# A change to a kernel

A Trainium2 kernel in raw Bass. Each change is traced through the code before it is run; then its result is given, and at the end why.

## The kernel

This version passes the check below.

~~~python
from contextlib import ExitStack
import concourse.bass as bass
from concourse import mybir
P = 128
ALU = mybir.AluOpType
ACT = mybir.ActivationFunctionType
F32 = mybir.dt.float32
F32R = mybir.dt.float32r
F16 = mybir.dt.float16
I32 = mybir.dt.int32
def dlrm_tower(nc, x, ids, tables, w_top1, b_top1, w_top2, b_top2, w_top3, out):
    batch, dim = x.shape
    n_tables = len(tables)
    feats = n_tables + 1
    hidden1, hidden2 = w_top2.shape
    pairs = feats * (feats - 1) // 2
    assert dim == P and feats <= 32 and w_top1.shape[0] == 2 * dim + pairs
    HALVES = 2
    UNITS = 2
    TILES = HALVES * UNITS
    UNIT = HALVES * P
    BLOCK = TILES * P
    BLOCKS = batch // BLOCK
    LANES = 4
    SLOT = P // LANES
    GCOLS = feats - 1
    QUADS = P // LANES
    FILL = 4
    GR_BANKS = QUADS // FILL
    COL_BANKS = -(-GCOLS // FILL)
    PAIR_CHUNKS = 3
    PCH = pairs // PAIR_CHUNKS
    assert PCH * PAIR_CHUNKS == pairs and PCH <= P
    N1, N2 = hidden1 // P, hidden2 // P
    pair_at = [g * feats - g * (g + 1) // 2 for g in range(GCOLS)]
    HOT = 6
    hot = sorted(sorted(range(n_tables), key=lambda f: (tables[f].shape[0], -f))[:HOT])
    cold = [f for f in range(n_tables) if f not in hot]
    DUOS = HOT // 2
    VOCAB = tables[hot[0]].shape[0]
    CHUNKS = -(-VOCAB // P)
    VP = VOCAB // CHUNKS
    assert VP * CHUNKS == VOCAB and VOCAB <= 2048 and all(tables[f].shape[0] == VOCAB for f in hot)
    in_rows = [0] + [f + 1 for f in cold]
    ROW_BANKS = -(-len(in_rows) // FILL)
    TP = DUOS + HALVES * ROW_BANKS
    ROWS_AT = (2 * DUOS, 2 * DUOS + ROW_BANKS)
    IDS_AT = DUOS - TP
    GR = HALVES * GR_BANKS
    gathers = [[k for k in range(FILL * b, min(FILL * b + FILL, len(in_rows))) if k > 0] for b in range(ROW_BANKS)]
    GATHERED = [16 * len(group) for group in gathers]
    PT = COL_BANKS + PAIR_CHUNKS
    MM = N1 + N2 + 1
    RING = 4
    AHEAD = RING - 1
    STEPS = DUOS * CHUNKS
    assert HOT % 2 == 0 and UNITS * TP % 2 == 0 and GR % 2 == 0 and STEPS % RING == 0 and AHEAD < CHUNKS
    GROWS = (LANES - 1) * SLOT + feats - 1
    def plan(first, last, u):
        steps = []
        def some(of, n=1):
            for _ in range(min(n, len(of))):
                steps.append(of.pop(0))
        gram0, gram1 = ([("gram", h, k) for k in range(GR_BANKS)] for h in range(HALVES))
        rows0, rows1 = ([("rows", h, k) for k in range(ROW_BANKS)] for h in range(HALVES))
        columns = [("columns", k, 0) for k in range(COL_BANKS)]
        packed_pairs = [("pairs", c, 0) for c in range(PAIR_CHUNKS)]
        if last:
            with_x = [("open1", n, 0) for n in range(N1)]
            with_pairs = [("more1", n, c) for c in range(PAIR_CHUNKS) for n in range(N1)]
            some(rows1)
            some(gram0, 2)
            some(rows1)
            steps.append(("commit", 0, 0))
            while rows1:
                some(gram0, 3)
                some(with_x)
                some(rows1)
            some(gram1, GR_BANKS)
            some(columns, COL_BANKS)
            some(packed_pairs, PAIR_CHUNKS)
            some(with_pairs, len(with_pairs))
            assert not (gram0 or with_x)
            return steps + [("wide2", c, 0) for c in range(N1)] + [("wide3", 0, 0)]
        hots = [("hot", d, c) for d in range(DUOS) for c in range(CHUNKS)]
        ids_ = [("ids", d, 0) for d in range(DUOS)]
        mlp = [("layer1", n, 0) for n in range(N1)] + [("layer2", n, 0) for n in range(N2)]
        mlp += [("weigh3", 0, 0), ("layer3", 0, 0)]
        if first or u == 0:
            mlp = packed_pairs = []
        if first or u == 1:
            columns = []
        if first and u == 0:
            gram0 = gram1 = rows1 = []
        steps.append(("lead", 0, 0))
        for s in range(GR_BANKS):
            some(packed_pairs)
            some(hots, -(-(len(hots) - ROW_BANKS) // (GR_BANKS - s)))
            some(gram0)
            if s % 2 == 1 and not packed_pairs:
                some(mlp)
        for s in range(ROW_BANKS):
            some(rows1)
            some(hots)
            if s == ROW_BANKS // 2:
                some(mlp)
        some(ids_)
        for s in range(GR_BANKS):
            some(gram1)
            if s == 0 and u == 0 and not first:
                steps.append(("commit", 0, 0))
            some(ids_)
            if s % 2 == 1:
                some(mlp)
            if u == 1 and not first and s >= 2:
                some(rows0)
        if first and u == 1:
            steps.append(("split_w1", 0, 0))
        while columns:
            some(rows0)
            some(columns)
        some(rows0, len(rows0))
        assert not (hots or mlp or packed_pairs or ids_ or gram0 or gram1 or rows1)
        return steps
    def runs(features):
        found, at = [], 0
        while at < len(features):
            n = 1
            while at + n < len(features) and features[at + n] - features[at + n - 1] == features[at + min(1, n)] - features[at]:
                n += 1
            found.append((at, features[at], features[at + 1] - features[at] if n > 1 else 1, n))
            at += n
        return found
    with ExitStack() as ctx:
        def sb(name, shape, dt=F32):
            return ctx.enter_context(nc.sbuf_tensor(name, shape, dt))
        def banks(name):
            return [ctx.enter_context(nc.psum_tensor(f"{name}{s}", [P, 512], F32)) for s in range(2)]
        def sem(name):
            return ctx.enter_context(nc.semaphore(name))
        index_both = sb("index", [P, HALVES, n_tables], I32)
        index = [index_both[:, s, :] for s in range(HALVES)]
        hot_all = sb("hot_all", [P, batch // P + 2 * HALVES, HOT], F16)
        hot_ids = [sb(f"hot_ids{s}", [P, HALVES, HOT], F16) for s in range(UNITS)]
        ids_cols = sb("ids_cols", [P, DUOS, 2 * UNIT], F16)
        onehot = sb("onehot", [P, RING, 2 * UNIT], F32R)
        high = sb("high", [P, HOT, CHUNKS, P], F32R)
        low = sb("low", [P, HOT, CHUNKS, P], F32R)
        rows = [sb(f"rows{s}", [P, len(in_rows), P]) for s in range(HALVES)]
        feat = sb("feat", [P, TILES, P, SLOT])
        x_high = sb("x_high", [P, BLOCK], F32R)
        x_low = sb("x_low", [P, BLOCK], F32R)
        gram = sb("gram", [P, GCOLS, P])
        packed = sb("packed", [P, LANES, pairs])
        pair_high = sb("pair_high", [P, PAIR_CHUNKS, BLOCK], F32R)
        pair_low = sb("pair_low", [P, PAIR_CHUNKS, BLOCK], F32R)
        h1 = sb("h1", [P, N1, BLOCK])
        h2 = packed[:].rearrange("q j p -> q (j p)")[:, 0:N2 * BLOCK].rearrange("p (c b) -> p c b", c=N2)
        w1x_high = sb("w1x_high", [P, hidden1], F32R)
        w1x_low = sb("w1x_low", [P, hidden1], F32R)
        w1p_high = sb("w1p_high", [P, PAIR_CHUNKS, hidden1], F32R)
        w1p_low = sb("w1p_low", [P, PAIR_CHUNKS, hidden1], F32R)
        w2 = sb("w2", [P, N1, hidden2])
        y = h1[0:1, 0, :]
        small = sb("small", [P, N2 + N1 + N2 + CHUNKS])
        w3, b1, b2 = small[:, 0:N2], small[:, N2:N2 + N1], small[:, N2 + N1:2 * N2 + N1]
        ones = feat[:, 0, 0, feats:feats + 1]
        row_of = small[:, 2 * N2 + N1:]
        ident = sb("ident", [P, P])
        ident16 = sb("ident16", [P, P], F16)
        raw = [h1[:, 2 * s:2 * s + 2, :].rearrange("p n b -> p (n b)").rearrange("p (c d) -> p c d", d=P)
               for s in range(2)]
        w1p = h1[:, 0:PAIR_CHUNKS, 0:hidden1]
        spare = packed[:].rearrange("q j p -> q (j p)")
        all_index = spare[:, 0:batch // P * n_tables].bitcast(I32).rearrange("p (t f) -> p t f", f=n_tables)
        row_of_int = spare[:, batch // P * n_tables:batch // P * n_tables + CHUNKS].bitcast(I32)
        w1x, w1x_again = spare[:, 0:hidden1], spare[:, hidden1:2 * hidden1]
        tp = banks("tp")
        ht = banks("ht")
        gr = banks("gr")
        cm = banks("cm")
        wide = ht + cm
        weights_landed = sem("weights_landed")
        raw_landed = [sem(f"raw_landed{s}") for s in range(2)]
        high_ready = sem("high_ready")
        low_ready = sem("low_ready")
        w1x_summed = sem("w1x_summed")
        w1_ready = sem("w1_ready")
        ident16_ready = sem("ident16_ready")
        ident_zeroed = sem("ident_zeroed")
        ident_ready = sem("ident_ready")
        row_of_made = sem("row_of_made")
        row_of_ready = sem("row_of_ready")
        feat_padded = sem("feat_padded")
        index_landed = [sem(f"index_landed{s}") for s in range(HALVES)]
        all_index_landed = sem("all_index_landed")
        hot_all_ready = sem("hot_all_ready")
        pair_high_ready = sem("pair_high_ready")
        w1_landed = sem("w1_landed")
        w1_high_ready = sem("w1_high_ready")
        x_high_ready = sem("x_high_ready")
        x_landed = [sem(f"x_landed{s}") for s in range(HALVES)]
        rows_landed = [[sem(f"rows_landed{s}_{k}") for k in range(ROW_BANKS)] for s in range(HALVES)]
        hot_ids_ready = sem("hot_ids_ready")
        tp_full = sem("tp_full")
        tp_taken = sem("tp_taken")
        onehot_ready = sem("onehot_ready")
        onehot_used = sem("onehot_used")
        ht_taken = sem("ht_taken")
        gr_full = sem("gr_full")
        gr0_taken = sem("gr0_taken")
        gr1_taken = sem("gr1_taken")
        pt_full = sem("pt_full")
        pt_taken = sem("pt_taken")
        weighed = sem("weighed")
        mm_full = sem("mm_full")
        mm_taken = sem("mm_taken")
        tile_begun = sem("tile_begun")
        x_committed = sem("x_committed")
        y_stored = sem("y_stored")
        WEIGHTS = 16 * 4
        W1 = 16 * 3
        block = ctx.enter_context(nc.Block())
        def peeled(eng, body):
            body(0)
            with eng.Fori(1, BLOCKS) as i:
                body(i)
            body(BLOCKS)
        def pt(i):
            return tp + gr if isinstance(i, int) and i == BLOCKS - 1 else cm
        def first(i):
            return isinstance(i, int) and i == 0
        def last(i):
            return isinstance(i, int) and i == BLOCKS
        @block.sync
        def _(sp):
            def load_unit(i, u):
                n = UNITS * i + u
                start = i * BLOCK + u * UNIT
                for h in range(HALVES):
                    if not (first(i) and u == 0):
                        sp.wait_ge(tp_full, TP * (n - 1) + ROWS_AT[h] + ROW_BANKS)
                    sp.dma_start(index[h], ids[bass.ds(start + h * P, P), :]).then_inc(index_landed[h], 16)
                    sp.dma_start(rows[h][:, 0, :], x[bass.ds(start + h * P, P), :]).then_inc(x_landed[h], 16)
            def load_raw(t):
                s = t % 2
                if t >= 2:
                    sp.wait_ge(low_ready, t - 1)
                sp.dma_start(raw[s][0:VP], tables[hot[t]].rearrange("(p c) d -> p c d", c=CHUNKS)) \
                    .then_inc(raw_landed[s], 16)
            def load_w1():
                sp.wait_ge(low_ready, HOT)
                sp.dma_start(w1p[0:PCH], w_top1[P:P + pairs, :].rearrange("(c p) n -> p c n", p=PCH)) \
                    .then_inc(w1_landed, 16)
                sp.wait_ge(hot_all_ready, 1)
                sp.dma_start(w1x, w_top1[0:P, :]).then_inc(w1_landed, 16)
                sp.dma_start(w1x_again, w_top1[P + pairs:2 * P + pairs, :]).then_inc(w1_landed, 16)
            def load_weights():
                sp.dma_start(w2[:], w_top2.rearrange("(c p) n -> p c n", p=P)).then_inc(weights_landed, 16)
                with nc.allow_non_contiguous_dma(reason="a few hundred words, once"):
                    sp.dma_start(w3, w_top3.rearrange("(c p) o -> p (c o)", p=P)).then_inc(weights_landed, 16)
                    sp.dma_start(b1, b_top1.rearrange("(c p) -> p c", p=P)).then_inc(weights_landed, 16)
                    sp.dma_start(b2, b_top2.rearrange("(c p) -> p c", p=P)).then_inc(weights_landed, 16)
            def body(i):
                if last(i):
                    return
                for u in range(UNITS):
                    load_unit(i, u)
                    if first(i) and u == 0:
                        for t in range(HOT):
                            load_raw(t)
                            if t == 1:
                                load_weights()
                        load_w1()
            peeled(sp, body)
        @block.gpsimd
        def _(pool):
            def constants():
                nc.gpsimd.memset(ident[:], 0.0).then_inc(ident_zeroed, 1)
                pool.wait_ge(ident_zeroed, 1)
                nc.gpsimd.affine_select(out=ident[:], in_=ident[:], compare_op=ALU.not_equal, fill=1.0, base=0,
                                        pattern=[[-1, P]], channel_multiplier=1).then_inc(ident_ready, 1)
                nc.gpsimd.iota(row_of_int, pattern=[[1, CHUNKS]], base=0, channel_multiplier=CHUNKS) \
                    .then_inc(row_of_made, 1)
            def body(i):
                if first(i):
                    constants()
                if last(i):
                    return
                for u in range(UNITS):
                    n = UNITS * i + u
                    for h in range(HALVES):
                        pool.wait_ge(index_landed[h], 16 * (n + 1))
                        if not (first(i) and u == 0):
                            pool.wait_ge(tp_full, TP * (n - 1) + ROWS_AT[h] + ROW_BANKS)
                        pool.sem_inc(tile_begun, 1)
                        for landed, group in zip(rows_landed[h], gathers):
                            for k in group:
                                f = cold[k - 1]
                                nc.gpsimd.indirect_dma_start(
                                    rows[h][:, k, :], None, tables[f][:, :],
                                    bass.IndirectOffsetOnAxis(ap=index[h][:, f:f + 1], axis=0)) \
                                    .then_inc(landed, 16)
            peeled(pool, body)
        @block.tensor
        def _(pe):
            def tp_bank(i, u, k):
                if not (first(i) and TP * u + k < 2):
                    pe.wait_ge(tp_taken, TP * (UNITS * i + u) + k - 1)
                return tp[(TP * u + k) % 2]
            def spread_ids(i, u, k, d):
                to = tp_bank(i, u, k)
                for e in range(2):
                    for h in range(HALVES):
                        at = (e * HALVES + h) * P
                        t = 2 * d + e
                        ins = nc.tensor.matmul(to[:, at:at + P], hot_ids[(u + (k >= DUOS)) % UNITS][:, h, t:t + 1].to_broadcast([P, P]),
                                               ident16[:], start=True, stop=True)
                ins.then_inc(tp_full, 1)
            def turn_rows(i, u, h, k):
                n = UNITS * i + u
                if k == 0:
                    pe.wait_ge(x_landed[h], 16 * (n + 1))
                pe.wait_ge(rows_landed[h][k], GATHERED[k] * (n + 1))
                to = tp_bank(i, u, ROWS_AT[h] + k)
                for r in range(FILL * k, min(FILL * k + FILL, len(in_rows))):
                    at = (r - FILL * k) * P
                    ins = nc.tensor.transpose(to[:, at:at + P], rows[h][:, r, :], ident[:])
                ins.then_inc(tp_full, 1)
            def look_up(i, u, d, c):
                n = UNITS * i + u
                if c == 0 and not (first(i) and u == 0 and d < 2):
                    pe.wait_ge(ht_taken, DUOS * n + d - 1)
                if c == 0 and first(i) and u == 0:
                    pe.wait_ge(low_ready, 2 * d + 2)
                pe.wait_ge(onehot_ready, STEPS * n + CHUNKS * d + c + 1)
                for e in range(2):
                    t = 2 * d + e
                    to = ht[(DUOS * u + d) % 2][:, e * UNIT:(e + 1) * UNIT]
                    moving = onehot[0:VP, (CHUNKS * d + c) % RING, e * UNIT:(e + 1) * UNIT]
                    nc.tensor.matmul(to, high[0:VP, t, c, :], moving, start=(c == 0 and e == 0), stop=False,
                                     skip_group_check=True)
                    ins = nc.tensor.matmul(to, low[0:VP, t, c, :], moving, start=False, stop=(c == CHUNKS - 1),
                                           skip_group_check=True)
                ins.then_inc(onehot_used, 1)
            def gram_bank(i, u, h, k):
                n = UNITS * i + u
                if k == 0:
                    pe.wait_ge(tp_taken, TP * n + ROWS_AT[h] + ROW_BANKS)
                    if h == 0:
                        pe.wait_ge(ht_taken, DUOS * (n + 1))
                m = GR * n + GR_BANKS * h + k
                if not (first(i) and u == 0 and h == 0 and k < 2):
                    pe.wait_ge((gr0_taken, gr1_taken)[k % 2], GR // 2 * n + (GR_BANKS * h + k) // 2)
                for q in range(FILL):
                    b = LANES * (FILL * k + q)
                    items = feat[:, HALVES * u + h, b:b + LANES, :]
                    ins = nc.tensor.matmul(gr[k % 2][0:GROWS, q * LANES * GCOLS:(q + 1) * LANES * GCOLS],
                                           items.rearrange("d j f -> d (j f)")[:, 1:1 + GROWS],
                                           items[:, :, 0:GCOLS], start=True, stop=True)
                ins.then_inc(gr_full, 1)
            def turn_columns(i, k):
                if k == 0:
                    pe.wait_ge(gr0_taken, GR // 2 * UNITS * (i + 1))
                    pe.wait_ge(gr1_taken, GR // 2 * UNITS * (i + 1))
                if k >= len(pt(i)):
                    pe.wait_ge(pt_taken, PT * i + k + 1 - len(pt(i)))
                for g in range(FILL * k, min(FILL * k + FILL, GCOLS)):
                    at = (g - FILL * k) * P
                    ins = nc.tensor.transpose(pt(i)[k % len(pt(i))][:, at:at + GROWS], gram[0:GROWS, g, :],
                                              ident[0:GROWS, 0:GROWS])
                ins.then_inc(pt_full, 1)
            def turn_pairs(i, c):
                k = COL_BANKS + c
                if c == 0:
                    pe.wait_ge(pt_taken, PT * i + COL_BANKS)
                else:
                    pe.wait_ge(pt_taken, PT * i + k + 1 - len(pt(i)))
                for j in range(LANES):
                    ins = nc.tensor.transpose(pt(i)[k % len(pt(i))][0:PCH, j * P:(j + 1) * P],
                                              packed[:, j, c * PCH:(c + 1) * PCH], ident[:])
                ins.then_inc(pt_full, 1)
            def mm_bank(i, k):
                if k == 0:
                    pe.wait_ge(pt_taken, PT * (i + 1) - 1)
                elif k >= 2:
                    pe.wait_ge(mm_taken, MM * i + k - 1)
                return cm[(PT + k) % 2]
            def layer1(i, n):
                to = mm_bank(i, n)
                if n == 0:
                    pe.wait_ge(x_committed, i + 1)
                    pe.wait_ge(w1_ready, 2)
                    pe.wait_ge(weights_landed, WEIGHTS)
                cols = slice(n * P, (n + 1) * P)
                parts = [(w1x_high[:, cols], w1x_low[:, cols], x_high[:], x_low[:])]
                parts += [(w1p_high[0:PCH, c, cols], w1p_low[0:PCH, c, cols], pair_high[0:PCH, c, :],
                           pair_low[0:PCH, c, :]) for c in range(PAIR_CHUNKS)]
                for c, (w_high, w_low, high_, low_) in enumerate(parts):
                    if n == 0 and c == 1:
                        pe.wait_ge(pt_taken, PT * (i + 1))
                    nc.tensor.matmul(to[:], w_high, high_, start=(c == 0), stop=False)
                    nc.tensor.matmul(to[:], w_high, low_, start=False, stop=False)
                    ins = nc.tensor.matmul(to[:], w_low, high_, start=False, stop=(c == PAIR_CHUNKS))
                ins.then_inc(mm_full, 1)
            def layer1_part(i, n, part):
                if n == 0:
                    if part == 0:
                        pe.wait_ge(x_committed, i + 1)
                        pe.wait_ge(mm_taken, MM * i)
                        pe.wait_ge(ht_taken, DUOS * UNITS * (i + 1))
                    else:
                        pe.wait_ge(pt_taken, PT * i + COL_BANKS + part)
                to, cols = wide[n], slice(n * P, (n + 1) * P)
                if part == 0:
                    w_high, w_low, high_, low_ = w1x_high[:, cols], w1x_low[:, cols], x_high[:], x_low[:]
                else:
                    w_high, w_low = w1p_high[0:PCH, part - 1, cols], w1p_low[0:PCH, part - 1, cols]
                    high_, low_ = pair_high[0:PCH, part - 1, :], pair_low[0:PCH, part - 1, :]
                nc.tensor.matmul(to[:], w_high, high_, start=(part == 0), stop=False)
                nc.tensor.matmul(to[:], w_high, low_, start=False, stop=False)
                ins = nc.tensor.matmul(to[:], w_low, high_, start=False, stop=(part == PAIR_CHUNKS))
                if part == PAIR_CHUNKS:
                    ins.then_inc(mm_full, 1)
            def layer2_wide(i, c):
                pe.wait_ge(mm_taken, MM * i + c + 1)
                for n in range(N2):
                    ins = nc.tensor.matmul(gr[n][:], w2[:, c, n * P:(n + 1) * P], h1[:, c, :],
                                           start=(c == 0), stop=(c == N1 - 1))
                    if c == N1 - 1:
                        ins.then_inc(mm_full, 1)
            def layer2(i, n):
                to = mm_bank(i, N1 + n)
                if n == 0:
                    pe.wait_ge(mm_taken, MM * i + N1)
                for c in range(N1):
                    ins = nc.tensor.matmul(to[:], w2[:, c, n * P:(n + 1) * P], h1[:, c, :],
                                           start=(c == 0), stop=(c == N1 - 1))
                ins.then_inc(mm_full, 1)
            def layer3(i):
                to = mm_bank(i, N1 + N2)
                pe.wait_ge(weighed, N2 * (i + 1))
                nc.tensor.matmul(to[0:1, :], ones, h2[:, 0, :], start=True, stop=True).then_inc(mm_full, 1)
            def layer3_wide(i):
                to = mm_bank(i, N1 + N2)
                for c in range(N2):
                    pe.wait_ge(mm_taken, MM * i + N1 + c + 1)
                    ins = nc.tensor.matmul(to[0:1, :], w3[:, c:c + 1], h2[:, c, :], start=(c == 0), stop=(c == N2 - 1))
                ins.then_inc(mm_full, 1)
            def body(i):
                if first(i):
                    pe.wait_ge(ident_ready, 1)
                    pe.wait_ge(ident16_ready, 1)
                    pe.wait_ge(feat_padded, 1)
                    pe.wait_ge(hot_ids_ready, 1)
                    for d in range(DUOS):
                        spread_ids(0, 0, d, d)
                for u in range(1 if last(i) else UNITS):
                    for what, a, b in plan(first(i), last(i), u):
                        if what == "ids":
                            if a == 0:
                                pe.wait_ge(hot_ids_ready, UNITS * i + u + 2)
                            spread_ids(i, u, DUOS + a, a)
                        elif what == "rows":
                            if a == 0:
                                turn_rows(i, u, a, b)
                            else:
                                turn_rows(i - (u == 0), (u + 1) % UNITS, a, b)
                        elif what == "hot":
                            look_up(i, u, a, b)
                        elif what == "gram":
                            gram_bank(i - (u == 0), (u + 1) % UNITS, a, b)
                        elif what == "columns":
                            turn_columns(i - 1, a)
                        elif what == "pairs":
                            turn_pairs(i - 1, a)
                        elif what == "layer1":
                            layer1(i - 1, a)
                        elif what == "open1":
                            layer1_part(i - 1, a, 0)
                        elif what == "more1":
                            layer1_part(i - 1, a, b + 1)
                        elif what == "layer2":
                            layer2(i - 1, a)
                        elif what == "wide2":
                            layer2_wide(i - 1, a)
                        elif what == "layer3":
                            layer3(i - 1)
                        elif what == "wide3":
                            layer3_wide(i - 1)
            peeled(pe, body)
        @block.scalar
        def _(act):
            def pick_ids(n, u):
                nc.scalar.copy(hot_ids[u][:], hot_all[:, bass.ds(HALVES * n, HALVES), :]).then_inc(hot_ids_ready, 1)
            def take_high(d):
                for t in (2 * d, 2 * d + 1):
                    act.wait_ge(raw_landed[t % 2], 16 * (t // 2 + 1))
                    nc.scalar.copy(high[0:VP, t], raw[t % 2][0:VP]).then_inc(high_ready, 1)
            def take_ids(i, u, k, d):
                n = UNITS * i + u
                act.wait_ge(tp_full, TP * n + k + 1)
                if d == 0 and k >= DUOS:
                    act.wait_ge(onehot_ready, STEPS * (n + 1))
                nc.scalar.copy(ids_cols[:, d, :], tp[(TP * u + k) % 2][:]).then_inc(tp_taken, 1)
            def take_rows(i, u, h, k):
                n = UNITS * i + u
                m = ROWS_AT[h] + k
                t = HALVES * u + h
                features = in_rows[FILL * k:FILL * k + FILL]
                act.wait_ge(tp_full, TP * n + m + 1)
                src = tp[(TP * u + m) % 2]
                if k == 0:
                    if t == 0 and not first(i):
                        act.wait_ge(x_committed, i)
                    if h == 0 and not first(i):
                        act.wait_ge(gr_full, GR * (n - 1))
                for at, f, step, count in runs(features):
                    to = feat[:, t, :, f:f + step * (count - 1) + 1:step]
                    ins = nc.scalar.copy(to.rearrange("d b f -> d f b"),
                                         src[:, at * P:(at + count) * P].rearrange("d (f b) -> d f b", b=P))
                ins.then_inc(tp_taken, 1)
            def take_looked_up(i, u, d):
                n = UNITS * i + u
                act.wait_ge(onehot_used, STEPS * n + CHUNKS * (d + 1))
                if d == 0 and not first(i):
                    act.wait_ge(gr_full, GR * (n - 1))
                a, b = hot[2 * d] + 1, hot[2 * d + 1] + 1
                for h in range(HALVES):
                    ins = nc.scalar.copy(feat[:, HALVES * u + h, :, a:b + 1:b - a].rearrange("d b e -> d e b"),
                                         ht[(DUOS * u + d) % 2][:].rearrange("d (e h b) -> d e h b", e=2, h=HALVES)
                                         [:, :, h, :])
                ins.then_inc(ht_taken, 1)
            def take_gram(i, u, h, k):
                act.wait_ge(gr_full, GR * (UNITS * i + u) + GR_BANKS * h + k + 1)
                quad = (HALVES * u + h) * QUADS + FILL * k
                for j in range(LANES):
                    part = slice(j * SLOT, j * SLOT + feats - 1)
                    src = gr[k % 2][part, 0:FILL * LANES * GCOLS].rearrange("p (q j g) -> p q j g", q=FILL, j=LANES)
                    ins = nc.scalar.copy(gram[part, :, quad:quad + FILL].rearrange("p g q -> p q g"), src[:, :, j, :])
                ins.then_inc(gr1_taken, 1)
            def take_pairs_high(i, c):
                k = COL_BANKS + c
                act.wait_ge(pt_full, PT * i + k + 1)
                nc.scalar.copy(pair_high[0:PCH, c, :], pt(i)[k % len(pt(i))][0:PCH, :]).then_inc(pair_high_ready, 1)
            def split_w1_high():
                act.wait_ge(w1_landed, W1)
                nc.scalar.copy(w1p_high[0:PCH], w1p[0:PCH]).then_inc(w1_high_ready, 1)
                act.wait_ge(w1x_summed, 1)
                nc.scalar.copy(w1x_high[:], w1x).then_inc(w1_high_ready, 1)
            def relu(i, k, to, bias, bank=None):
                act.wait_ge(mm_full, MM * i + k + 1)
                nc.scalar.activation(to, (bank or cm[(PT + k) % 2])[:], ACT.Relu, bias=bias).then_inc(mm_taken, 1)
            def give_y(i):
                act.wait_ge(mm_full, MM * (i + 1))
                nc.scalar.copy(y.rearrange("o (q j) -> o j q", j=LANES),
                               cm[(PT + N1 + N2) % 2][0:1, :].rearrange("o (j q) -> o j q", j=LANES)).then_inc(mm_taken, 1)
                act.wait_ge(mm_taken, MM * (i + 1))
                act.dma_start(out[bass.ds(i * BLOCK, BLOCK), :].rearrange("b o -> o b"), y).then_inc(y_stored, 16)
            def body(i):
                if first(i):
                    act.dma_start(all_index, ids.rearrange("(t p) f -> p t f", p=P)).then_inc(all_index_landed, 16)
                    act.wait_ge(hot_all_ready, 1)
                    for u in range(UNITS):
                        pick_ids(u, u)
                    take_high(0)
                    for d in range(DUOS):
                        take_ids(0, 0, d, d)
                for u in range(1 if last(i) else UNITS):
                    for what, a, b in plan(first(i), last(i), u):
                        if what == "ids":
                            take_ids(i, u, DUOS + a, a)
                            if a == DUOS - 1:
                                pick_ids(UNITS * i + u + 2, u)
                        elif what == "rows":
                            if a == 0:
                                take_rows(i, u, a, b)
                            else:
                                take_rows(i - (u == 0), (u + 1) % UNITS, a, b)
                        elif what == "hot" and b == 0 and first(i) and u == 0 and a + 1 < DUOS:
                            take_high(a + 1)
                        elif what == "hot" and b == CHUNKS - 1:
                            take_looked_up(i, u, a)
                        elif what == "gram" and b % 2 == 1:
                            take_gram(i - (u == 0), (u + 1) % UNITS, a, b)
                        elif what == "split_w1":
                            split_w1_high()
                        elif what == "pairs":
                            take_pairs_high(i - 1, a)
                        elif what == "layer1":
                            relu(i - 1, a, h1[:, a, :], b1[:, a:a + 1])
                        elif what == "more1" and b == PAIR_CHUNKS - 1:
                            relu(i - 1, a, h1[:, a, :], b1[:, a:a + 1], wide[a])
                        elif what == "wide2" and a == N1 - 1:
                            for n in range(N2):
                                relu(i - 1, N1 + n, h2[:, n, :], b2[:, n:n + 1], gr[n])
                        elif what == "layer2":
                            relu(i - 1, N1 + a, h2[:, a, :], b2[:, a:a + 1])
                        elif what in ("layer3", "wide3"):
                            give_y(i - 1)
                    if (u == UNITS - 1 or last(i)) and not first(i):
                        act.wait_ge(y_stored, 16 * i)
            peeled(act, body)
        @block.vector
        def _(dve):
            def take_low(d):
                for t in (2 * d, 2 * d + 1):
                    dve.wait_ge(high_ready, t + 1)
                    nc.vector.tensor_tensor(low[0:VP, t], raw[t % 2][0:VP], high[0:VP, t].bitcast(F32),
                                            ALU.subtract).then_inc(low_ready, 1)
            def split_w1():
                dve.wait_ge(w1_landed, W1)
                nc.vector.tensor_tensor(w1x, w1x, w1x_again, ALU.add).then_inc(w1x_summed, 1)
                dve.wait_ge(w1_high_ready, 1)
                nc.vector.tensor_tensor(w1p_low[0:PCH], w1p[0:PCH], w1p_high[0:PCH].bitcast(F32),
                                        ALU.subtract).then_inc(w1_ready, 1)
                dve.wait_ge(w1_high_ready, 2)
                nc.vector.tensor_tensor(w1x_low[:], w1x, w1x_high[:].bitcast(F32), ALU.subtract).then_inc(w1_ready, 1)
            def make_onehot(i, u, m):
                n = UNITS * i + u
                d, c = divmod(m, CHUNKS)
                if c == 0:
                    if first(i) and u == 0:
                        dve.wait_ge(tp_taken, d + 1)
                    else:
                        dve.wait_ge(tp_taken, TP * n + IDS_AT + d + 1)
                if not (first(i) and u == 0 and m < RING):
                    dve.wait_ge(onehot_used, STEPS * n + m - RING + 1)
                nc.vector.tensor_scalar(onehot[0:VP, m % RING, :], ids_cols[0:VP, d, :], row_of[0:VP, c:c + 1], None,
                                        ALU.is_equal).then_inc(onehot_ready, 1)
            def take_gram(i, u, h, k):
                dve.wait_ge(gr_full, GR * (UNITS * i + u) + GR_BANKS * h + k + 1)
                quad = (HALVES * u + h) * QUADS + FILL * k
                for j in range(LANES):
                    part = slice(j * SLOT, j * SLOT + feats - 1)
                    src = gr[k % 2][part, 0:FILL * LANES * GCOLS].rearrange("p (q j g) -> p q j g", q=FILL, j=LANES)
                    ins = nc.vector.tensor_copy(gram[part, :, quad:quad + FILL].rearrange("p g q -> p q g"),
                                                src[:, :, j, :])
                ins.then_inc(gr0_taken, 1)
            def commit_x(i):
                dve.wait_ge(tp_taken, TP * (UNITS * i - 1) + ROWS_AT[1] + 1)
                block_x = feat[:, :, :, 0].rearrange("d t (q j) -> d t q j", j=LANES)
                high_, low_ = (part[:].rearrange("d (j t q) -> d t q j", j=LANES, t=TILES) for part in (x_high, x_low))
                nc.vector.tensor_copy(high_, block_x).then_inc(x_high_ready, 1)
                dve.wait_ge(x_high_ready, i)
                nc.vector.tensor_tensor(low_, block_x, high_.bitcast(F32), ALU.subtract).then_inc(x_committed, 1)
            def take_columns(i, k):
                dve.wait_ge(pt_full, PT * i + k + 1)
                for g in range(FILL * k, min(FILL * k + FILL, GCOLS)):
                    at = (g - FILL * k) * P
                    src = pt(i)[k % len(pt(i))][:, at:at + P].rearrange("q (j f) -> q j f", j=LANES)
                    ins = nc.vector.tensor_copy(packed[:, :, pair_at[g]:pair_at[g] + feats - 1 - g],
                                                src[:, :, g:feats - 1])
                ins.then_inc(pt_taken, 1)
            def take_pairs(i, c):
                k = COL_BANKS + c
                dve.wait_ge(pt_full, PT * i + k + 1)
                dve.wait_ge(pair_high_ready, PAIR_CHUNKS * i + c + 1)
                nc.vector.tensor_tensor(pair_low[0:PCH, c, :], pt(i)[k % len(pt(i))][0:PCH, :], pair_high[0:PCH, c, :].bitcast(F32),
                                        ALU.subtract).then_inc(pt_taken, 1)
            def weigh3(i):
                dve.wait_ge(mm_taken, MM * i + N1 + 1)
                nc.vector.tensor_scalar(h2[:, 0, :], h2[:, 0, :], w3[:, 0:1], None, ALU.mult).then_inc(weighed, 1)
                dve.wait_ge(weighed, N2 * i + 1)
                dve.wait_ge(mm_taken, MM * i + N1 + 2)
                nc.vector.scalar_tensor_tensor(h2[:, 0, :], h2[:, 1, :], w3[:, 1:2], h2[:, 0, :], ALU.mult, ALU.add) \
                    .then_inc(weighed, 1)
            def body(i):
                if first(i):
                    nc.vector.memset(feat[:, :, :, feats:SLOT], 1.0).then_inc(feat_padded, 1)
                    dve.wait_ge(row_of_made, 1)
                    nc.vector.tensor_copy(row_of, row_of_int).then_inc(row_of_ready, 1)
                    dve.wait_ge(row_of_ready, 1)
                    dve.wait_ge(ident_ready, 1)
                    nc.vector.tensor_copy(ident16[:], ident[:]).then_inc(ident16_ready, 1)
                    nc.vector.memset(hot_all[:, batch // P:, :], 0.0)
                    dve.wait_ge(all_index_landed, 16)
                    for at, f, step, count in runs(hot):
                        ins = nc.vector.tensor_copy(hot_all[:, 0:batch // P, at:at + count],
                                                    all_index[:, :, f:f + step * (count - 1) + 1:step])
                    ins.then_inc(hot_all_ready, 1)
                    take_low(0)
                for u in range(1 if last(i) else UNITS):
                    for what, a, b in plan(first(i), last(i), u):
                        if what == "lead" and not last(i):
                            for m in range(AHEAD):
                                make_onehot(i, u, m)
                        elif what == "hot":
                            m = CHUNKS * a + b
                            if first(i) and u == 0 and b == CHUNKS // 2 and a + 1 < DUOS:
                                take_low(a + 1)
                            if m + AHEAD < STEPS:
                                make_onehot(i, u, m + AHEAD)
                        elif what == "gram" and b % 2 == 0:
                            take_gram(i - (u == 0), (u + 1) % UNITS, a, b)
                        elif what == "columns":
                            take_columns(i - 1, a)
                        elif what == "pairs":
                            take_pairs(i - 1, a)
                        elif what == "commit":
                            commit_x(i)
                        elif what == "weigh3":
                            weigh3(i - 1)
                        elif what == "split_w1":
                            split_w1()
            peeled(dve, body)
def kernel(**inputs):
    import numpy as _np
    import concourse.bacc as _bacc
    from concourse import mybir as _mybir
    from concourse.bass_utils import run_bass_kernel_spmd as _run
    nc = _bacc.Bacc("TRN2", target_bir_lowering=False, num_devices=1)
    arrays, dram = {}, {}
    for name, value in inputs.items():
        a = _np.ascontiguousarray(value)
        arrays[f"in_{name}"] = a
        dram[name] = nc.dram_tensor(f"in_{name}", a.shape, _mybir.dt.from_np(a.dtype), kind="ExternalInput").ap()
    tables = [dram[f"tbl_{n}"] for n in range(dram["ids"].shape[1])]
    batch = dram["ids"].shape[0]
    out = nc.dram_tensor("out_y", (batch, 1), _mybir.dt.float32, kind="ExternalOutput").ap()
    dlrm_tower(nc, dram["r_dense_features"], dram["ids"], tables, dram["W_top1"], dram["b_top1"],
               dram["W_top2"], dram["b_top2"], dram["W_top3"], out)
    r = _run(nc, [arrays], core_ids=[0])
    return r.results[0]["out_y"]
~~~

## The check

Each version is built for the chip and then run in the instruction-level simulator with its race detector on. The run must end, and the outputs must be finite and agree with the reference within bounds. A version can fail by a data race, a semaphore race, a deadlock, NaN or inf, wrong values, a read of memory that it has not written, or a refusal by the build. The simulator fills memory that was never written with NaN and refuses most reads of bytes that still belong to an earlier tile.

## Change 1, to the kernel above

~~~diff
--- before.py
+++ after.py
@@ -76,6 +76,8 @@
                 some(gram0, 3)
                 some(with_x)
                 some(rows1)
+            some(gram1, 1)
+            steps.append(("split_w2", 0, 0))
             some(gram1, GR_BANKS)
             some(columns, COL_BANKS)
             some(packed_pairs, PAIR_CHUNKS)
@@ -179,6 +181,10 @@
         ht = banks("ht")
         gr = banks("gr")
         cm = banks("cm")
+        over_high, over_low = (part[:].rearrange("p t c d -> p (t c d)") for part in (high, low))
+        w2_high, w2_low = (part[:, 0:N1 * hidden2].rearrange("p (c n) -> p c n", c=N1) for part in (over_high, over_low))
+        h1_high, h1_low = (part[:, N1 * hidden2:N1 * (hidden2 + BLOCK)].rearrange("p (c b) -> p c b", c=N1)
+                           for part in (over_high, over_low))
         wide = ht + cm
         weights_landed = sem("weights_landed")
         raw_landed = [sem(f"raw_landed{s}") for s in range(2)]
@@ -212,6 +218,10 @@
         gr1_taken = sem("gr1_taken")
         pt_full = sem("pt_full")
         pt_taken = sem("pt_taken")
+        w2_high_ready = sem("w2_high_ready")
+        w2_ready = sem("w2_ready")
+        h1_high_ready = sem("h1_high_ready")
+        h1_ready = sem("h1_ready")
         weighed = sem("weighed")
         mm_full = sem("mm_full")
         mm_taken = sem("mm_taken")
@@ -228,6 +238,8 @@
             body(BLOCKS)
         def pt(i):
             return tp + gr if isinstance(i, int) and i == BLOCKS - 1 else cm
+        def gram_banks(i, h):
+            return gr + tp if isinstance(i, int) and i == BLOCKS - 1 and h == 1 else gr
         def first(i):
             return isinstance(i, int) and i == 0
         def last(i):
@@ -349,13 +361,15 @@
                     pe.wait_ge(tp_taken, TP * n + ROWS_AT[h] + ROW_BANKS)
                     if h == 0:
                         pe.wait_ge(ht_taken, DUOS * (n + 1))
-                m = GR * n + GR_BANKS * h + k
+                ring = gram_banks(i, h)
+                to = ring[k % len(ring)]
+                more = len(ring) - 2
                 if not (first(i) and u == 0 and h == 0 and k < 2):
-                    pe.wait_ge((gr0_taken, gr1_taken)[k % 2], GR // 2 * n + (GR_BANKS * h + k) // 2)
+                    pe.wait_ge((gr0_taken, gr1_taken)[k % 2], GR // 2 * n + (GR_BANKS * h + k - min(more, k // 2 * 2)) // 2)
                 for q in range(FILL):
                     b = LANES * (FILL * k + q)
                     items = feat[:, HALVES * u + h, b:b + LANES, :]
-                    ins = nc.tensor.matmul(gr[k % 2][0:GROWS, q * LANES * GCOLS:(q + 1) * LANES * GCOLS],
+                    ins = nc.tensor.matmul(to[0:GROWS, q * LANES * GCOLS:(q + 1) * LANES * GCOLS],
                                            items.rearrange("d j f -> d (j f)")[:, 1:1 + GROWS],
                                            items[:, :, 0:GCOLS], start=True, stop=True)
                 ins.then_inc(gr_full, 1)
@@ -423,10 +437,14 @@
                 if part == PAIR_CHUNKS:
                     ins.then_inc(mm_full, 1)
             def layer2_wide(i, c):
-                pe.wait_ge(mm_taken, MM * i + c + 1)
+                pe.wait_ge(w2_ready, 1)
+                pe.wait_ge(h1_ready, c + 1)
                 for n in range(N2):
-                    ins = nc.tensor.matmul(gr[n][:], w2[:, c, n * P:(n + 1) * P], h1[:, c, :],
-                                           start=(c == 0), stop=(c == N1 - 1))
+                    cols = slice(n * P, (n + 1) * P)
+                    nc.tensor.matmul(gr[n][:], w2_high[:, c, cols], h1_high[:, c, :], start=(c == 0), stop=False)
+                    nc.tensor.matmul(gr[n][:], w2_high[:, c, cols], h1_low[:, c, :], start=False, stop=False)
+                    ins = nc.tensor.matmul(gr[n][:], w2_low[:, c, cols], h1_high[:, c, :],
+                                           start=False, stop=(c == N1 - 1))
                     if c == N1 - 1:
                         ins.then_inc(mm_full, 1)
             def layer2(i, n):
@@ -536,7 +554,7 @@
                 quad = (HALVES * u + h) * QUADS + FILL * k
                 for j in range(LANES):
                     part = slice(j * SLOT, j * SLOT + feats - 1)
-                    src = gr[k % 2][part, 0:FILL * LANES * GCOLS].rearrange("p (q j g) -> p q j g", q=FILL, j=LANES)
+                    src = gram_banks(i, h)[k % len(gram_banks(i, h))][part, 0:FILL * LANES * GCOLS].rearrange("p (q j g) -> p q j g", q=FILL, j=LANES)
                     ins = nc.scalar.copy(gram[part, :, quad:quad + FILL].rearrange("p g q -> p q g"), src[:, :, j, :])
                 ins.then_inc(gr1_taken, 1)
             def take_pairs_high(i, c):
@@ -591,6 +609,12 @@
                             relu(i - 1, a, h1[:, a, :], b1[:, a:a + 1])
                         elif what == "more1" and b == PAIR_CHUNKS - 1:
                             relu(i - 1, a, h1[:, a, :], b1[:, a:a + 1], wide[a])
+                            act.wait_ge(mm_taken, MM * (i - 1) + a + 1)
+                            nc.scalar.copy(h1_high[:, a, :], h1[:, a, :]).then_inc(h1_high_ready, 1)
+                        elif what == "split_w2":
+                            act.wait_ge(onehot_used, STEPS * UNITS * BLOCKS)
+                            act.wait_ge(weights_landed, WEIGHTS)
+                            nc.scalar.copy(w2_high, w2[:]).then_inc(w2_high_ready, 1)
                         elif what == "wide2" and a == N1 - 1:
                             for n in range(N2):
                                 relu(i - 1, N1 + n, h2[:, n, :], b2[:, n:n + 1], gr[n])
@@ -633,7 +657,7 @@
                 quad = (HALVES * u + h) * QUADS + FILL * k
                 for j in range(LANES):
                     part = slice(j * SLOT, j * SLOT + feats - 1)
-                    src = gr[k % 2][part, 0:FILL * LANES * GCOLS].rearrange("p (q j g) -> p q j g", q=FILL, j=LANES)
+                    src = gram_banks(i, h)[k % len(gram_banks(i, h))][part, 0:FILL * LANES * GCOLS].rearrange("p (q j g) -> p q j g", q=FILL, j=LANES)
                     ins = nc.vector.tensor_copy(gram[part, :, quad:quad + FILL].rearrange("p g q -> p q g"),
                                                 src[:, :, j, :])
                 ins.then_inc(gr0_taken, 1)
@@ -658,6 +682,10 @@
                 dve.wait_ge(pair_high_ready, PAIR_CHUNKS * i + c + 1)
                 nc.vector.tensor_tensor(pair_low[0:PCH, c, :], pt(i)[k % len(pt(i))][0:PCH, :], pair_high[0:PCH, c, :].bitcast(F32),
                                         ALU.subtract).then_inc(pt_taken, 1)
+            def take_h1_low(n):
+                dve.wait_ge(h1_high_ready, n + 1)
+                nc.vector.tensor_tensor(h1_low[:, n, :], h1[:, n, :], h1_high[:, n, :].bitcast(F32),
+                                        ALU.subtract).then_inc(h1_ready, 1)
             def weigh3(i):
                 dve.wait_ge(mm_taken, MM * i + N1 + 1)
                 nc.vector.tensor_scalar(h2[:, 0, :], h2[:, 0, :], w3[:, 0:1], None, ALU.mult).then_inc(weighed, 1)
@@ -701,6 +729,11 @@
                             commit_x(i)
                         elif what == "weigh3":
                             weigh3(i - 1)
+                        elif what == "split_w2":
+                            dve.wait_ge(w2_high_ready, 1)
+                            nc.vector.tensor_tensor(w2_low, w2[:], w2_high.bitcast(F32), ALU.subtract).then_inc(w2_ready, 1)
+                        elif what == "more1" and b == PAIR_CHUNKS - 1:
+                            take_h1_low(a)
                         elif what == "split_w1":
                             split_w1()
             peeled(dve, body)
~~~

### Trace

1. Hunks in order.
- `plan`, last branch: one `gram1` step, then `split_w2`, then the other `gram1` steps.
- New views `w2_high/w2_low` and `h1_high/h1_low` lie over tensors `high` and `low`.
- Four new semaphores: `w2_high_ready`, `w2_ready`, `h1_high_ready`, `h1_ready`.
- `gram_banks(i, h)` gives `gr + tp` for the final block's h=1, else `gr`.
- `gram_bank` takes its bank from that ring and alters its wait value.
- `layer2_wide` has new waits and three matmuls per (c, n).
- Both `take_gram` functions read the ring.
- ACT gains an h1 copy after the wide relu, and the w2 copy.
- DVE gains `take_h1_low` and the w2 subtract.

2. Sizes. Inputs are not printed, so they are inferred. `raw` views two rows of h1 (2·512 = 1024 words) as (c, 128), which gives CHUNKS=8. The slice `2:4` of h1 and the four-bank `wide` give N1=4, hidden1=512. `gr[n]` bounds N2 at 2, and hidden2=256 fits `h2` in `packed`. For feats=27, pairs=351, PCH=117, GCOLS=26, ROW_BANKS=6, TP=15, GR=16, PT=10, MM=7. `high` holds 6·8·128 = 6144 words per partition. The overlay takes w2 at 0:1024 and h1 at 1024:3072, which fits and is disjoint. Even CHUNKS=4 would give exactly 3072. No SBUF is added.

3. Does every queue see the same plan? The last plan is r0, gram0 0-1, r1, commit, gram0 2-4, open1, r2, gram0 5-7, open1, r3, open1, r4, open1, r5, gram1 0, split_w2, gram1 1-7, columns 0-6, pairs 0-2, twelve more1, four wide2, wide3. `some(gram1, GR_BANKS)` pops min(8, 7), so nothing is lost. The PE chain has no arm for `split_w2` and skips it.

4. Which calls get four banks? The body passes `i - (u == 0)`. In `body(BLOCKS)`, u=0, that is the int BLOCKS-1 with unit 1, for both h; only h=1 selects `gr + tp`. In the Fori the index is not an int, so unit 0 of the final block stays on `gr`. `body(0)` would match only for BLOCKS=1. PE, ACT and DVE evaluate the same function with the same arguments, so producer and consumers agree on banks.

5. Wait values, n = 2(BLOCKS-1)+1, above base 8n. The value is (8 + k - min(2, k//2·2))//2: k=0,1 give 4; k=2,3 give 4; k=4,5 give 5; k=6,7 give 6. Bank k=0 is gr0, last used by h0 k=6, the fourth even take: 4 is right. k=4 reuses gr0 from h1 k=0, the fifth take: 5. k=6 reuses tp0 from k=2, the sixth: 6. Odd k is the same on `gr1_taken`. With two banks `more` is 0 and the old formula returns.

6. Is tp0 free at k=2? At k=0 PE passed `tp_taken >= TP*n + ROWS_AT[h] + ROW_BANKS` = 15n+18. Fills are numbered up to 15n+17, ids for the padding unit included, so 18 is all of them, and only ACT increments it. No transpose into tp is issued again before `turn_columns`, whose k=0 waits for 16·BLOCKS on both gr counters, covering gram reads of tp as well. The collision rule in the Trainium skill's PSUM page is by bank and quadrant; here every handover of a tp bank passes through a semaphore. Even k is read by DVE, odd k by ACT, from different banks, as 4 divides evenly into parity.

7. Can w2_high overwrite a table still in use? ACT waits `onehot_used >= STEPS * UNITS * BLOCKS`, the total of all look_ups in bodies 0 to BLOCKS-1. The increment sits on the last matmul of a step, and the Trainium skill's TensorE page says matmuls start and complete in program order, so all reads of high and low are over. DVE's older read of `high` in `take_low` was waited by PE through `low_ready`, so it precedes too. `weights_landed >= 64` is all four loads.

8. DVE's subtract writes `low[0:1024]`. It waits `w2_high_ready`, behind ACT's wait on PE, so it inherits both the end of the PE reads and the landing of w2. Partitions above VP of the table tensors were perhaps never written; the new views write all 128 before PE reads them.

9. h1 chain. ACT relu waits `mm_full` 7i+a+1 and increments `mm_taken`; ACT then waits `mm_taken >= MM*(i-1)+a+1`, where the outer i is BLOCKS, so the value is the fresh count (seven per earlier block: 4+2+1). The Trainium skill's VectorE page warns that same-engine order does not make a read after write safe, for ScalarE too; this wait closes it. The copy then increments `h1_high_ready`, DVE waits n+1, reads h1 and h1_high, writes h1_low and increments `h1_ready`.

10. Removed wait: `mm_taken >= MM*i + c + 1`. PE now waits `h1_ready >= c+1`, which lies behind that relu and the copy. gr0/gr1 as outputs: columns and pairs used gr for k=2,3,6,7. PE already waited `pt_taken >= PT*i + COL_BANKS + part`, reaching 10 at part 3, and DVE's last increments follow `pair_high_ready`. Both readers are out.

11. Accumulation: for each n, start only at c=0 on the first of three matmuls, stop only at c=3 on the third. The n=0 and n=1 groups are open together but in two different banks, so neither start clears the other's bits. `mm_full` rises twice, as before. The products hh + hl + lh are layer 1's scheme. Operands are both F32R, produced by an ACT copy and a DVE subtract as layer 1's weight and pair halves are. Moving width is 512 columns, one bank.

12. Does `give_y` overwrite h1[0] while DVE reads it? It waits `mm_full` 7(i+1), after PE's wide layers, which waited `h1_ready` 4. Closed. `h2` over `packed` is written after PE finished the pair transposes.

13. Cycle? ACT's split waits only on past PE work; DVE's split waits on ACT. PE, meanwhile in gram1 up to k=3, needs nothing newer than gram0 and ACT's take of r5, issued before ACT's split; k=4 needs the DVE take issued before its split, and k=5 needs ACT's take after its split. ACT's relu a needs PE part 3 of n=a, which waits on no h1 semaphore. Layer 3 needs relus placed after the four copies. No cycle is found.

14. API: slices of merged contiguous views, `.bitcast(F32)` on an AP, and indexing by `cols` all have forms already in use. Each new semaphore is incremented by one engine, with no clear.

15. Weighing: no fault is found. The riskiest new access is the overlay of w2/h1 halves on the hot tables, closed by `act.wait_ge(onehot_used, STEPS * UNITS * BLOCKS)`; next is gram in tp, closed by the `tp_taken` wait at k=0. The forecast is a pass.

Verdict before the run: it passes the check (chance of passing: 90 in 100).

### Result

The version passed the check.

## Why change 1 passed

A near version failed with a data race:

~~~text
PsumBankConflict: PSUM bank conflict (core 0): Activation READ(ht0) and the earlier DVE READ(ht0) both use PSUM bank 2, partitions 0-31, and nothing orders them: the earlier instruction is DVE instruction #596 and engine Activation is only synchronized with DVE instructions through #595.
[cut]
~~~

From that version to this one:

~~~diff
--- before.py
+++ after.py
@@ -221,5 +221,5 @@
         w2_high_ready = sem("w2_high_ready")
         w2_ready = sem("w2_ready")
-        h1_made = sem("h1_made")
+        h1_high_ready = sem("h1_high_ready")
         h1_ready = sem("h1_ready")
         weighed = sem("weighed")
@@ -609,5 +609,7 @@
                             relu(i - 1, a, h1[:, a, :], b1[:, a:a + 1])
                         elif what == "more1" and b == PAIR_CHUNKS - 1:
-                            relu(i - 1, a, h1_high[:, a, :], b1[:, a:a + 1], wide[a])
+                            relu(i - 1, a, h1[:, a, :], b1[:, a:a + 1], wide[a])
+                            act.wait_ge(mm_taken, MM * (i - 1) + a + 1)
+                            nc.scalar.copy(h1_high[:, a, :], h1[:, a, :]).then_inc(h1_high_ready, 1)
                         elif what == "split_w2":
                             act.wait_ge(onehot_used, STEPS * UNITS * BLOCKS)
@@ -681,9 +683,6 @@
                 nc.vector.tensor_tensor(pair_low[0:PCH, c, :], pt(i)[k % len(pt(i))][0:PCH, :], pair_high[0:PCH, c, :].bitcast(F32),
                                         ALU.subtract).then_inc(pt_taken, 1)
-            def split_h1(i, n):
-                dve.wait_ge(mm_full, MM * i + n + 1)
-                nc.vector.tensor_scalar(h1[:, n, :], wide[n][:], b1[:, n:n + 1], 0.0, ALU.add, ALU.max).then_inc(h1_made, 1)
-                dve.wait_ge(h1_made, n + 1)
-                dve.wait_ge(mm_taken, MM * i + n + 1)
+            def take_h1_low(n):
+                dve.wait_ge(h1_high_ready, n + 1)
                 nc.vector.tensor_tensor(h1_low[:, n, :], h1[:, n, :], h1_high[:, n, :].bitcast(F32),
                                         ALU.subtract).then_inc(h1_ready, 1)
@@ -735,5 +734,5 @@
                             nc.vector.tensor_tensor(w2_low, w2[:], w2_high.bitcast(F32), ALU.subtract).then_inc(w2_ready, 1)
                         elif what == "more1" and b == PAIR_CHUNKS - 1:
-                            split_h1(i - 1, a)
+                            take_h1_low(a)
                         elif what == "split_w1":
                             split_w1()
~~~

The easiest place to break was the reading of the wide layer-1 sums. `wide = ht + cm`, so unit 0 lies in `ht0`. In this version only ACT reads that bank, through `relu(i - 1, a, h1[:, a, :], b1[:, a:a + 1], wide[a])`. DVE's `take_h1_low` works from SBUF, on `h1` and `h1_high`, after `dve.wait_ge(h1_high_ready, n + 1)`. ACT's own read of `h1` is held by `act.wait_ge(mm_taken, MM * (i - 1) + a + 1)`.

The near version let both engines read the bank. ACT ran `relu(i - 1, a, h1_high[:, a, :], ...)` and DVE ran `nc.vector.tensor_scalar(h1[:, n, :], wide[n][:], ...)`, each released by the same `mm_full` count. Neither waited for the other before its read; DVE's `mm_taken` wait came only afterwards. The message names an ACT read and a DVE read of `ht0` in bank 2. DVE #596 is likely that `tensor_scalar` at n=0, since the message does not print the instruction.

The deciding rule is in the message and in the Trainium skill's PSUM page: two engines may not use one bank and quadrant together, even when both only read. The page measured ScalarE and VectorE reads colliding on trn2; the near kernel itself was not run on a chip.

The trace in hindsight. The forecast was right, with one gap. Step 9 traced the h1 chain that decides the case, but never asked whether ACT and DVE both read `wide`. Step 6 applied the bank rule to tp alone, and step 15 ranked the overlay and gram in tp as riskiest.

Step 13 is false in "ACT's split waits only on past PE work": it also waits `weights_landed`, raised by the sync queue's DMAs, as step 7 had said. No cycle follows, since those loads wait on nothing in the final body.

The recounted values stand: waits 4, 4, 4, 4, 5, 5, 6, 6 for k=0 to 7, and 15n+18 fills. Step 2's sizes, such as feats=27, rest on inputs that are not printed. The pass settles the overlay and tp doubts for the checker only.

To carry over. When a change splits a PSUM result into high and low halves on two engines, check that the two engines' reads of the bank are ordered, or that only one engine reads it and the other works from an SBUF copy behind a semaphore. A shared wait on the matmul's count orders neither reader against the other.
